# A change to a kernel

A Trainium2 kernel in raw Bass. Each change is traced through the code before it is run; then its result is given, and at the end why.

## The inputs

From the reference program:

~~~python
kernel_name = 'mk_prb_d1_jaxref_r8_0e0523'
~~~

The reference program's inputs, by name, type and shape:

~~~text
L0_attn_x: float32 [32, 256, 128]
L0_attn_Wq: float32 [128, 128]
L0_attn_bq: float32 [128]
L0_attn_Wk: float32 [128, 128]
L0_attn_bk: float32 [128]
L0_attn_Wv: float32 [128, 128]
L0_attn_bv: float32 [128]
L0_attn_Wl: float32 [128, 128]
L0_attn_bl: float32 [128]
L0_attn_Wo: float32 [128, 128]
L0_attn_bo: float32 [128]
L0_ffn_gate_w: float32 [128, 8]
L0_ffn_gate_b: float32 [8]
L0_ffn_w1: float32 [8, 128, 512]
L0_ffn_b1: float32 [8, 512]
L0_ffn_w2: float32 [8, 512, 128]
L0_ffn_b2: float32 [8, 128]
L0_ffn_ln_g: float32 [128]
L0_ffn_ln_b: float32 [128]
~~~

## The kernel

This version passes the check below. Parts that the changes do not touch are left out, as marked.

~~~python
from contextlib import ExitStack
import numpy as np
import concourse.bass as bass
from concourse import mybir
from concourse.alu_op_type import AluOpType as ALU
F32 = mybir.dt.float32
F32R = mybir.dt.float32r
ACT = mybir.ActivationFunctionType
AX = mybir.AxisListType
P = 128
D = 128
SEQ = 256
BLK = 512
T = BLK // P
H = 16
HD = D // H
PL = H // 4
E = 8
FF = 512
FC = FF // P
NCH = E * FC
EPS = 1e-5
TEMP = 0.9
# ... lines 24 to 26 left out
LAG = 8
DVE_CHUNKS = (0, 2, 4, 6)
PSLOTS = 2
UNITS = H
# ... lines 31 to 42 stand in the diff
          ln_g, ln_b, out):
    NB = x.shape[0] * x.shape[1] // BLK
    x_blk = x.rearrange("(b s) (p u) d -> b p s (u d)", s=2, u=2)
    out_blk = out.rearrange("(b s) (p u) d -> b p s (u d)", s=2, u=2)
    with ExitStack() as ctx:
        def sb(name, shape, dt=F32):
            return ctx.enter_context(nc.sbuf_tensor(name, shape, dt))
        def ps(name, shape):
            return ctx.enter_context(nc.psum_tensor(name, shape, F32))
        def sem(name):
            return ctx.enter_context(nc.semaphore(name))
        q_dram = nc.dram_tensor("q_dram", [4, 32, PL, BLK], F32).ap()
        k_dram = nc.dram_tensor("k_dram", [4, 32, PL, BLK], F32).ap()
        m_dram = nc.dram_tensor("m_dram", [4, PL, BLK], F32).ap()
        g_dram = nc.dram_tensor("g_dram", [E, BLK], F32).ap()
        o_dram = nc.dram_tensor("o_dram", [4, 32, PL, BLK], F32).ap()
        w1_hi, w1_lo = sb("w1_hi", [P, NCH, P], F32R), sb("w1_lo", [P, NCH, P], F32R)
        w2_hi, w2_lo = sb("w2_hi", [P, NCH, P], F32R), sb("w2_lo", [P, NCH, P], F32R)
        wq_hi, wq_lo = sb("wq_hi", [P, D], F32R), sb("wq_lo", [P, D], F32R)
        wk_hi, wk_lo = sb("wk_hi", [P, D], F32R), sb("wk_lo", [P, D], F32R)
        wv_hi, wv_lo = sb("wv_hi", [P, D], F32R), sb("wv_lo", [P, D], F32R)
        gw_hi, gw_lo = sb("gw_hi", [P, E], F32R), sb("gw_lo", [P, E], F32R)
# ... lines 65 to 73 left out
        ident = sb("ident", [P, P])
        gw_raw = sb("gw_raw", [P, E])
        before = sb("before", [P, E, E])
        pause = sb("pause", [P, 1])
        half = sb("half", [P, T])
# ... lines 79 to 85 stand in the diff
        mx = sb("mx", [P, T, H])
        mT = sb("mT", [H, BLK], F32R)
        prob = sb("prob", [P, PSLOTS, 2, BLK])
# ... lines 89 to 94 stand in the diff
        gT = sb("gT", [E, BLK])
        G = sb("G", [P, E, BLK])
        h = sb("h", [P, HRING, BLK])
        h_hi, h_lo = sb("h_hi", [P, RING, BLK], F32R), sb("h_lo", [P, RING, BLK], F32R)
# ... lines 99 to 102 left out
        up_ps = ps("up_ps", [P, 2, BLK])
        y_ps = ps("y_ps", [P, 2, BLK])
        s_ps = ps("s_ps", [P, 2, 2, BLK])
        a_ps, b_ps = y_ps[:, 0, :], y_ps[:, 1, :]
# ... lines 107 to 117 stand in the diff
        rstd_ready = sem("rstd_ready")
        xn_ready = sem("xn_ready")
        xres_ready = sem("xres_ready")
        xT_ps_ready = sem("xT_ps_ready")
        xT_step = sem("xT_step")
        qkvg_ps = sem("qkvg_ps")
        strips_set = sem("strips_set")
        strips_stored = sem("strips_stored")
        qk_split = sem("qk_split")
        v_ready = sem("v_ready")
        z_step = sem("z_step")
        keep_step = sem("keep_step")
        qk_stored = sem("qk_stored")
# ... lines 131 to 134 left out
        mT_ready = sem("mT_ready")
        m_stored = sem("m_stored")
        m_loaded = sem("m_loaded")
        exp_done = sem("exp_done")
        av_done = sem("av_done")
        o_out = sem("o_out")
# ... lines 141 to 144 left out
        base_ready = sem("base_ready")
        gexp_ready = sem("gexp_ready")
        gate_step = sem("gate_step")
        gT_ps_ready = sem("gT_ps_ready")
# ... lines 149 to 155 stand in the diff
        split_step = sem("split_step")
        down_done = sem("down_done")
        acc_step = sem("acc_step")
        accT_ps_ready = sem("accT_ps_ready")
        ln2_step = sem("ln2_step")
        rstd2_ready = sem("rstd2_ready")
        fin_step = sem("fin_step")
        out_done = sem("out_done")
        W_SMALL = 16 * 18
        LN1, LN2, ZST, KEEP, GST, NORM = 3, 4, 3, 6, 4, 2
        ACC = 2 * E
        def unit(n):
            return n // 4, n % 2 * 2, n // 2 % 2
        def gelus(b, n):
            return b * (2 * NCH - len(DVE_CHUNKS)) + 2 * (n + 1) - sum(m <= n for m in DVE_CHUNKS)
        def lows(b, n):
            return b * (NCH - len(DVE_CHUNKS)) + n + 1 - sum(m <= n for m in DVE_CHUNKS)
        def split_of(b, n):
# ... lines 174 to 179 stand in the diff
        w2_v = w2.rearrange("e (c p) d -> p (e c) d", p=P)
        halves = [w1_v[:, 0:4, :], w1_v[:, 4:8, :], w2_v[:, 0:16, :], w2_v[:, 16:32, :]]
        block = ctx.enter_context(nc.Block())
        @block.sync
        def _(sp):
            sp.dma_start(x_sb[:, :, :].rearrange("p (s u) d -> p s (u d)", s=2), x_blk[0]).then_inc(x_in, 16)
# ... lines 186 to 191 left out
            def store_qk():
                for dram, t, src in ((q_dram, q_hl, (0, 0, 1)), (k_dram, k_hl, (0, 1, 0))):
                    for c in range(3):
                        sp.dma_start(dram[:, 8 * c:8 * c + 8, :, :].rearrange("j r g n -> (r g) j n"),
                                     t[:, src[c], :].bitcast(F32)).then_inc(qk_stored, 16)
            def load_qk():
                for side, planes in enumerate((slice(0, PL // 2), slice(PL // 2, PL))):
                    for strips, dram in ((Qs, q_dram), (Ks, k_dram)):
                        sp.dma_start(strips[:, planes, :].bitcast(F32),
# ... lines 201 to 235 stand in the diff
                store_o(slice(PL // 2, PL))
# ... lines 237 to 243 stand in the diff
            sp.wait_ge(qk_split, 4)
            store_qk()
            sp.wait_ge(qk_stored, 96)
            sp.wait_ge(strips_stored, 128)
            load_qk()
# ... lines 249 to 255 stand in the diff
            nc.gpsimd.memset(before[:, :, :], 1.0)
            nc.gpsimd.memset(half[:, :], -0.5).then_inc(const_ready, 1)
            pool.wait_ge(const_ready, 1)
            nc.gpsimd.affine_select(out=ident[:, :], in_=ident[:, :], compare_op=ALU.not_equal, fill=1.0,
                                    base=0, pattern=[[-1, P]], channel_multiplier=1).then_inc(const_ready, 1)
            nc.gpsimd.affine_select(out=before[:, :, :], in_=before[:, :, :], compare_op=ALU.is_gt, fill=0.0,
                                    base=0, pattern=[[1, E], [-1, E]], channel_multiplier=0).then_inc(const_ready, 1)
            pool.wait_ge(const_ready, 3)
            def rstd_of(b):
                pool.wait_ge(ln1_step, b * LN1 + 3)
                nc.gpsimd.tensor_tensor(rstd[:, :], vare[:, :], half[:, :], ALU.pow).then_inc(rstd_ready, 1)
            def residual(b, first):
                if not first:
                    pool.wait_ge(base_ready, b)
                pool.wait_ge(x_in, b * 16 + 16)
                nc.gpsimd.tensor_tensor(xres[:, :, :], x_sb[:, :, :], res_bias[:, :].unsqueeze(1).broadcast_to((P, T, D)),
                                        ALU.add).then_inc(xres_ready, 1)
            def low_part(b, n):
                pool.wait_ge(gelu_done, gelus(b, n))
                if n >= RING:
                    pool.wait_ge(down_done, b * NCH + n - RING + 1)
                nc.gpsimd.tensor_tensor(h_lo[:, n % RING, :], h[:, n % HRING, :], h_hi[:, n % RING, :].bitcast(F32),
                                        ALU.subtract).then_inc(lo_done, 1)
# ... lines 279 to 319 stand in the diff
                             (b2_sb[:, :], b2t), (gb_bc[:, :], gate_b.partition_broadcast(P)),
# ... lines 321 to 326 left out
                    act.dma_start(dram[j, 24:32], Ks[0:8, :, :].bitcast(F32)).then_inc(strips_stored, 16)
# ... lines 328 to 334 stand in the diff
                    act.wait_ge(av_done, b * UNITS + n - PSLOTS + 1)
                nc.scalar.activation(prob[:, n % PSLOTS], s_ps[:, n % 2], ACT.Exp, scale=SCALE).then_inc(exp_done, 1)
            def gelu(b, n, stage_free):
                act.wait_ge(up_done, b * NCH + n + 1)
                if n >= HRING:
                    act.wait_ge(*split_of(b, n - HRING))
                nc.scalar.activation(h[:, n % HRING, :], up_ps[:, n % 2, :], ACT.Gelu, bias=b1_sb[:, n:n + 1]).then_inc(gelu_done, 1)
                if n in DVE_CHUNKS:
                    return
                if n == STAGE + 1:
                    act.wait_ge(*stage_free)
# ... lines 346 to 372 stand in the diff
                count = [0]
# ... lines 374 to 403 left out
            def norm_stats(b, src, st, agg, ve, steps, per):
                for t in range(T):
                    last = nc.vector.bn_stats(st[:, t, :], src(t))
# ... lines 407 to 409 left out
                for t in range(T):
                    last = nc.vector.bn_aggr(agg[:, t, :], st[:, t, :])
# ... lines 412 to 414 left out
            def ln1_stats(b):
                dve.wait_ge(x_in, b * 16 + 16)
                norm_stats(b, lambda t: x_sb[:, t, :], stats, mv, vare, ln1_step, LN1)
            def ln1_apply(b):
                dve.wait_ge(rstd_ready, b + 1)
                for t in range(T):
# ... lines 421 to 452 stand in the diff
                nc.vector.tensor_tensor(cmp_b[:, :, :, :], other, mine, ALU.is_gt).then_inc(keep_step, 1)
                dve.wait_ge(keep_step, b * KEEP + 2)
                nc.vector.tensor_tensor(cmp_a[:, :, :, :].rearrange("p t e f -> p t (e f)"),
                                        cmp_a[:, :, :, :].rearrange("p t e f -> p t (e f)"),
                                        before[:, :, :].rearrange("p e f -> p (e f)").unsqueeze(1).broadcast_to((P, T, E * E)),
                                        ALU.mult).then_inc(keep_step, 1)
                dve.wait_ge(keep_step, b * KEEP + 4)
# ... lines 460 to 467 stand in the diff
                g, j, s = unit(n)
                dve.wait_ge(scores_ready, b * 2 * UNITS + n + 1)
                heads = slice(4 * j + g, 4 * j + g + 5, 4)
                nc.vector.tensor_reduce(mx[:, 2 * s:2 * s + 2, heads].rearrange("p u j -> p j u"),
                                        s_ps[:, n % 2].rearrange("p j (u k) -> p j u k", u=2),
                                        axis=AX.X, op=ALU.max).then_inc(max_done, 1)
            def take_mT(b, first):
                dve.wait_ge(mT_ps_ready, b + 1)
                if not first:
                    dve.wait_ge(m_stored, b * 16)
                nc.vector.tensor_copy(mT[:, :], mT_ps).then_inc(mT_ready, 1)
            def gates(b):
                dve.wait_ge(gexp_ready, b + 1)
                nc.vector.tensor_tensor(gexp[:, :, :], gexp[:, :, :], keep[:, :, :], ALU.mult).then_inc(gate_step, 1)
                dve.wait_ge(gate_step, b * GST + 1)
                nc.vector.tensor_reduce(gsum[:, :], gexp[:, :, :], axis=AX.X, op=ALU.add).then_inc(gate_step, 1)
                dve.wait_ge(gate_step, b * GST + 2)
                nc.vector.reciprocal(gsum[:, :], gsum[:, :]).then_inc(gate_step, 1)
                dve.wait_ge(gate_step, b * GST + 3)
                nc.vector.tensor_tensor(gate[:, :, :], gexp[:, :, :], gsum[:, :].unsqueeze(2).broadcast_to((P, T, E)),
                                        ALU.mult).then_inc(gate_step, 1)
            def take_gT(b, first):
# ... lines 490 to 496 stand in the diff
                    dve.wait_ge(o_stored, b * 32)
                nc.vector.tensor_copy(o_sb[:, g, :], up_ps[:, g % 2, :]).then_inc(o_out, 1)
            def attn_norm(b):
                dve.wait_ge(o_loaded, b * 32 + 32)
# ... lines 501 to 510 stand in the diff
                if n == STAGE:
                    dve.wait_ge(*stage_free)
                dve.wait_ge(gelu_done, gelus(b, n))
                nc.vector.tensor_copy(h_hi[:, n % RING, :], h[:, n % HRING, :]).then_inc(split_step, 1)
                dve.wait_ge(split_step, split_of(b, n)[1] - 1)
                nc.vector.tensor_tensor(h_lo[:, n % RING, :], h[:, n % HRING, :], h_hi[:, n % RING, :].bitcast(F32),
                                        ALU.subtract).then_inc(split_step, 1)
            def gate_y(b, e):
                if e == 0:
                    dve.wait_ge(g_loaded, b * 16 + 16)
                dve.wait_ge(down_done, b * NCH + FC * (e + 1))
                if e >= 2:
                    dve.wait_ge(acc_step, b * ACC + 2 * e - 1)
                dst = accT[:, :] if e == 0 else y_g[:, :]
                nc.vector.scalar_tensor_tensor(dst, y_ps[:, e % 2, :], b2_sb[:, e:e + 1], G[:, e, :], ALU.add, ALU.mult).then_inc(acc_step, 1)
            def add_y(b, e):
                if e == 0:
                    return
                dve.wait_ge(acc_step, b * ACC + 2 * e)
                nc.vector.tensor_tensor(accT[:, :], accT[:, :], y_g[:, :], ALU.add).then_inc(acc_step, 2 if e == E - 1 else 1)
# ... lines 531 to 610 stand in the diff
                nc.tensor.matmul(dst, w_hi, m_hi, start=first, stop=False)
                nc.tensor.matmul(dst, w_lo, m_hi, start=False, stop=False)
                return nc.tensor.matmul(dst, w_hi, m_lo, start=False, stop=last)
            def setup():
# ... lines 615 to 617 left out
                nc.tensor.transpose(a_ps[:, D:2 * D], xn[:, 2, :], ident[:, :]).then_inc(setup_pe, 1)
                pe.wait_ge(dve_const, 4)
                nc.tensor.matmul(b_ps[:, 0:D], base[:, 1, :], xres[:, 0, :], start=True, stop=True)
                nc.tensor.matmul(b_ps[:, D:2 * D], base[:, 2, :], xn[:, 3, :], start=True, stop=True)
# ... lines 622 to 650 stand in the diff
                if n == 0:
                    pe.wait_ge(qk_loaded[0], b * 32 + 32)
                if n == UNITS // 2:
                    pe.wait_ge(qk_loaded[1], b * 32 + 32)
                if n >= 2:
                    pe.wait_ge(max_done, b * UNITS + n - 1)
                for u in range(2):
                    for d in range(2):
                        rows = slice(32 * (j + d), 32 * (j + d) + 24)
                        last = nc.tensor.matmul(s_ps[:, n % 2, d, u * SEQ:(u + 1) * SEQ],
# ... lines 661 to 663 left out
            def make_mT(b):
                pe.wait_ge(max_done, b * UNITS + UNITS)
                for t in range(T):
                    last = nc.tensor.transpose(mT_ps[:, t * P:(t + 1) * P], mx[:, t, :], ident[:, :])
                last.then_inc(mT_ps_ready, 1)
            def soft_scores(b, n):
# ... lines 670 to 672 left out
                if n >= 2:
                    pe.wait_ge(exp_done, b * UNITS + n - 1)
                for u in range(2):
                    for d in range(2):
                        rows = slice(32 * (j + d), 32 * (j + d) + 25)
                        last = nc.tensor.matmul(s_ps[:, n % 2, d, u * SEQ:(u + 1) * SEQ],
                                                Ks[rows, g, s * SEQ + u * P:s * SEQ + (u + 1) * P],
                                                Qs[rows, g, s * SEQ:(s + 1) * SEQ], start=True, stop=True)
# ... lines 681 to 688 stand in the diff
                for u in range(2):
                    for d in range(2):
                        rows = slice(32 * (j + d), 32 * (j + d) + 2 * HD)
                        last = nc.tensor.matmul(up_ps[rows, g % 2, s * SEQ:(s + 1) * SEQ], V1[:, 2 * s + u, 4 * (j + d) + g, :],
                                                prob[:, n % PSLOTS, d, u * SEQ:(u + 1) * SEQ], start=u == 0, stop=u == 1)
# ... lines 694 to 701 stand in the diff
                pe.wait_ge(*b_ps_used)
                for t in range(T):
# ... lines 704 to 724 stand in the diff
                              first=c == 0, last=c == FC - 1).then_inc(down_done, 1)
            def make_accT(b):
                pe.wait_ge(acc_step, b * ACC + ACC)
# ... lines 728 to 738 stand in the diff
                for n in range(UNITS):
# ... lines 740 to 791 stand in the diff
    from concourse.bass_utils import run_bass_kernel_spmd as _run
    a = {n: np.ascontiguousarray(v) for n, v in inputs.items()}
    chan = np.arange(D).reshape(4, PL, HD).transpose(2, 1, 0).reshape(-1)
# ... lines 795 to 817 left out
~~~

## The check

Each version is built for the chip and then run in the instruction-level simulator with its race detector on. The run must end, and the outputs must be finite and agree with the reference within bounds. A version can fail by a data race, a semaphore race, a deadlock, NaN or inf, wrong values, a read of memory that it has not written, or a refusal by the build. The simulator fills memory that was never written with NaN and refuses most reads of bytes that still belong to an earlier tile. The race detector takes semaphore waits and drains, with what follows from them, as order. Queue order serves between TensorE's matmuls and transposes, except in the row-tile case below; on another engine it does not order a compute instruction's write after an earlier compute instruction's read, whatever the distance. It also counts as data races, when nothing orders them, two engines on one PSUM bank and 32-partition quadrant, reads included; two matmuls from different row tiles of one tiling mode into one bank and quadrant; and two Pool instructions in which different Q7 cores both read or both write the same 16 partitions, the cores being counted from each operand's start partition. A wait on an engine's compute instruction covers its earlier compute instructions. Most reads of SBUF or PSUM bytes last written under another tensor's name are refused, padding included.

## Change 1, to the kernel above

~~~diff
--- before.py
+++ after.py
@@ -31,12 +31,14 @@
 MAX0 = 10
 NORM_AT = 6
 WO_AT = 10
+STORE_AT = 18
 MT_AT = 28
 STAGE = 6
 DOWN_AT = (-1, -1, -1, 0, 1, 2, 3, 4)
-GT_AT = 1
 ACCT_AT = 6
 XT_AT = 8
+LOGIT_AT = 10
+GEXP_AT = 13
 QK_AT = 11
 UP0_AT = 13
 def build(nc, x, wq, bq, wk, bk, wv, bv, wl, wlp, bl, blp, wo, bo, gate_w, gate_b, w1, b1t, w2, b2t,
@@ -79,7 +81,6 @@
         x_sb = sb("x_sb", [P, T, D])
         stats, mv, vare, rstd = sb("stats", [P, T, 6]), sb("mv", [P, T, 2]), sb("vare", [P, T]), sb("rstd", [P, T])
         xn = sb("xn", [P, T, D])
-        xT_next = sb("xT_next", [P, 2, BLK], F32R)
         xT = sb("xT", [P, 2, BLK], F32R)
         Qs, Ks = sb("Qs", [P, PL, BLK], F32R), sb("Ks", [P, PL, BLK], F32R)
         V1 = sb("V1", [P, T, H, 2 * HD])
@@ -89,6 +90,7 @@
         o_sb = sb("o_sb", [P, PL, BLK])
         num, den = sb("num", [P, BLK]), sb("den", [P, BLK])
         xres, base = sb("xres", [P, T, D]), sb("base", [P, T, D])
+        z0 = sb("z0", [P, T, E])
         z, gexp, gate = sb("z", [P, T, E]), sb("gexp", [P, T, E]), sb("gate", [P, T, E])
         keep, gmax, gsum = sb("keep", [P, T, E]), sb("gmax", [P, T]), sb("gsum", [P, T])
         cmp_a, cmp_b = sb("cmp_a", [P, T, E, E]), sb("cmp_b", [P, T, E, E])
@@ -107,11 +109,10 @@
         mT_ps = s_ps[0:H, 0, 0, :]
         w_in = sem("w_in")
         stage_in = [sem("stage_in0"), sem("stage_in1")]
-        stage_used = sem("stage_used")
+        w_ready = [sem(f"w_ready{n}") for n in range(4)]
         small_ready = sem("small_ready")
         const_ready = sem("const_ready")
         dve_const = sem("dve_const")
-        w_hi_done = sem("w_hi_done")
         setup_pe = sem("setup_pe")
         x_in = sem("x_in")
         ln1_step = sem("ln1_step")
@@ -149,7 +150,6 @@
         gT_ready = sem("gT_ready")
         g_stored = sem("g_stored")
         g_loaded = sem("g_loaded")
-        xT_moved = sem("xT_moved")
         up_done = sem("up_done")
         gelu_done = sem("gelu_done")
         lo_done = sem("lo_done")
@@ -174,6 +174,14 @@
             if n in DVE_CHUNKS:
                 return split_step, b * 2 * len(DVE_CHUNKS) + 2 * DVE_CHUNKS.index(n) + 2
             return lo_done, lows(b, n)
+        def split_w(engine, n):
+            stage = G[:, 4 * (n % 2):4 * (n % 2) + 4, :].rearrange("p a (b c) -> p (a b) c", c=P)
+            hi, lo = ((w1_hi, w1_lo), (w2_hi, w2_lo))[n // 2]
+            at = slice(16 * (n % 2), 16 * (n % 2) + 16)
+            engine.wait_ge(stage_in[n % 2], 16 * (n // 2) + 16)
+            engine.tensor_copy(hi[:, at, :], stage).then_inc(w_ready[n], 1)
+            engine.wait_ge(w_ready[n], 1)
+            engine.tensor_tensor(lo[:, at, :], stage, hi[:, at, :].bitcast(F32), ALU.subtract).then_inc(w_ready[n], 1)
         def has_max_unit(n):
             return MAX0 <= n < MAX0 + UNITS
         w1_v = w1.rearrange("e d f -> d e f")
@@ -201,35 +209,30 @@
                                      dram[:, :, planes, :].rearrange("j r g n -> (j r) g n")).then_inc(qk_loaded[side], 16)
             def store_o(planes):
                 sp.dma_start(o_dram[:, :, planes, :].rearrange("j r g n -> (j r) g n"), o_sb[:, planes, :]).then_inc(o_stored, 16)
-            def block_moves(b, x_next, first=False, last=False):
+            def block_moves(b, x_next=None, first=False):
                 s = (lambda v: v) if isinstance(b, int) else sp.snap
-                w_split, w_qks, w_max = s(b * 4 + 8), s(b * 96 + 192), s(b + 1)
-                w_16, w_scores = s(b * 16 + 16), s(b * 2 * UNITS + 2 * UNITS)
+                w_1, w_16, w_split, w_qks = s(b + 1), s(b * 16 + 16), s(b * 4 + 8), s(b * 96 + 192)
                 w_ohalf, w_olast, w_o2 = s(b * 4 + 2), s(b * 4 + 4), s(b * 32 + 32)
-                w_acc, w_up, w_xt = s(b * ACC), s(b * NCH), s(b * 2 + 2)
-                sp.wait_ge(mT_ready, w_max)
-                sp.dma_start(m_dram.rearrange("j g n -> (j g) n"), mT[:, :].bitcast(F32)).then_inc(m_stored, 16)
-                sp.wait_ge(m_stored, w_16)
-                sp.dma_start(Qs[24:P:32, :, :].bitcast(F32), m_dram).then_inc(m_loaded, 16)
-                sp.wait_ge(xn_ready, w_max)
-                sp.wait_ge(xres_ready, w_max)
-                sp.dma_start(x_sb[:, :, :].rearrange("p (s u) d -> p s (u d)", s=2), x_next).then_inc(x_in, 16)
-                if not first:
-                    sp.wait_ge(up_done, w_up)
-                else:
-                    sp.wait_ge(xT_step, w_xt)
-                sp.dma_start(xT[:, :, :].bitcast(F32), xT_next[:, :, :].bitcast(F32)).then_inc(xT_moved, 16)
-                sp.wait_ge(gT_ready, w_max)
+                w_acc, w_scores = s(b * ACC), s(b * 2 * UNITS + 2 * UNITS)
+                sp.wait_ge(gT_ready, w_1)
                 sp.dma_start(g_dram, gT[:, :]).then_inc(g_stored, 16)
                 sp.wait_ge(g_stored, w_16)
                 if not first:
                     sp.wait_ge(acc_step, w_acc)
                 else:
-                    sp.wait_ge(stage_used, 4)
+                    for n in range(4):
+                        sp.wait_ge(w_ready[n], 2)
                 sp.dma_start(G[:, :, :], g_dram.partition_broadcast(P)).then_inc(g_loaded, 16)
+                if x_next is not None:
+                    sp.wait_ge(xres_ready, w_1)
+                    sp.dma_start(x_sb[:, :, :].rearrange("p (s u) d -> p s (u d)", s=2), x_next).then_inc(x_in, 16)
+                sp.wait_ge(mT_ready, w_1)
+                sp.dma_start(m_dram.rearrange("j g n -> (j g) n"), mT[:, :].bitcast(F32)).then_inc(m_stored, 16)
+                sp.wait_ge(m_stored, w_16)
+                sp.dma_start(Qs[24:P:32, :, :].bitcast(F32), m_dram).then_inc(m_loaded, 16)
                 sp.wait_ge(o_out, w_ohalf)
                 store_o(slice(0, PL // 2))
-                if not last:
+                if x_next is not None:
                     sp.wait_ge(qk_split, w_split)
                     store_qk()
                 sp.wait_ge(o_out, w_olast)
@@ -237,7 +240,7 @@
                 sp.wait_ge(o_stored, w_o2)
                 sp.dma_start(num[:, :], o_dram[:, 0:8, :, :].rearrange("j r g n -> (r g) j n")).then_inc(o_loaded, 16)
                 sp.dma_start(den[:, :], o_dram[:, 8:16, :, :].rearrange("j r g n -> (r g) j n")).then_inc(o_loaded, 16)
-                if not last:
+                if x_next is not None:
                     sp.wait_ge(qk_stored, w_qks)
                     sp.wait_ge(scores_ready, w_scores)
                     load_qk()
@@ -249,7 +252,7 @@
             block_moves(0, x_blk[1], first=True)
             with sp.Fori(0, NB - 2) as i:
                 block_moves(i + 1, x_blk[2:NB][i])
-            block_moves(NB - 1, x_blk[NB - 1], last=True)
+            block_moves(NB - 1)
         @block.gpsimd
         def _(pool):
             nc.gpsimd.memset(ident[:, :], 0.0)
@@ -279,41 +282,33 @@
             def rstd2_of(b):
                 pool.wait_ge(ln2_step, b * LN2 + 3)
                 nc.gpsimd.tensor_tensor(rstd2[:, :], vare2[:, :], half[:, :], ALU.pow).then_inc(rstd2_ready, 1)
-            def result(b):
+            def scale(b):
                 pool.wait_ge(ln2_step, b * LN2 + 4)
                 nc.gpsimd.tensor_tensor(fin[:, :, :], fin[:, :, :], lng_bc[:, :].unsqueeze(1).broadcast_to((P, T, D)),
                                         ALU.mult).then_inc(fin_step, 1)
+            def add_base(b):
+                pool.wait_ge(base_ready, b + 1)
                 pool.wait_ge(fin_step, b * 2 + 1)
                 nc.gpsimd.tensor_tensor(fin[:, :, :], fin[:, :, :], base[:, :, :], ALU.add).then_inc(fin_step, 1)
-            def split_w(n):
-                stage = G[:, 4 * (n % 2):4 * (n % 2) + 4, :].rearrange("p a (b c) -> p (a b) c", c=P)
-                hi, lo = ((w1_hi, w1_lo), (w2_hi, w2_lo))[n // 2]
-                at = slice(16 * (n % 2), 16 * (n % 2) + 16)
-                pool.wait_ge(stage_in[n % 2], 16 * (n // 2) + 16)
-                nc.gpsimd.tensor_copy(hi[:, at, :], stage).then_inc(w_hi_done, 1)
-                pool.wait_ge(w_hi_done, n + 1)
-                nc.gpsimd.tensor_tensor(lo[:, at, :], stage, hi[:, at, :].bitcast(F32), ALU.subtract).then_inc(stage_used, 1)
-            pool.sem_inc(out_done, 16)
-            rstd_of(0)
-            pool.wait_ge(small_ready, 1)
-            residual(0, True)
-            for n in range(4):
-                split_w(n)
-            rstd_of(1)
-            with pool.Fori(0, NB - 1) as i:
+            def turn(b, first):
                 for n in range(NCH):
                     if n not in DVE_CHUNKS:
-                        low_part(i, n)
+                        low_part(b, n)
                     if n == WO_AT + 1:
-                        residual(i + 1, False)
-                rstd_of(i + 2)
-                rstd2_of(i)
-                result(i)
-            for n in range(NCH):
-                if n not in DVE_CHUNKS:
-                    low_part(NB - 1, n)
-            rstd2_of(NB - 1)
-            result(NB - 1)
+                        if not first:
+                            add_base(b - 1)
+                        residual(b, first)
+                rstd_of(b + 1)
+                rstd2_of(b)
+                scale(b)
+            rstd_of(0)
+            for n in (1, 3):
+                split_w(nc.gpsimd, n)
+            pool.wait_ge(small_ready, 1)
+            turn(0, True)
+            with pool.Fori(1, NB) as i:
+                turn(i, False)
+            add_base(NB - 1)
         @block.scalar
         def _(act):
             for dst, src in ((wo_sb[:, :], wo), (gw_raw[:, :], gate_w), (b1_sb[:, :], b1t),
@@ -328,7 +323,7 @@
             act.wait_ge(small_ready, 1)
             def gate_exp(b):
                 act.wait_ge(z_step, b * ZST + 2)
-                nc.scalar.activation(gexp[:, :, :], z[:, :, :], ACT.Exp, scale=1.0 / TEMP).then_inc(gexp_ready, 1)
+                nc.scalar.activation(gexp[:, :, :], z0[:, :, :], ACT.Exp, scale=1.0 / TEMP).then_inc(gexp_ready, 1)
             def softmax_exp(b, n):
                 act.wait_ge(scores_ready, b * 2 * UNITS + UNITS + n + 1)
                 if n >= PSLOTS:
@@ -346,27 +341,28 @@
                 if n >= RING:
                     act.wait_ge(down_done, b * NCH + n - RING + 1)
                 nc.scalar.activation(h_hi[:, n % RING, :], up_ps[:, n % 2, :], ACT.Gelu, bias=b1_sb[:, n:n + 1]).then_inc(gelu_done, 1)
-            def softmax_phase(b):
-                gate_exp(b)
-                for n in range(UNITS):
-                    softmax_exp(b, n)
             def store_out(b):
                 act.wait_ge(fin_step, b * 2 + 2)
                 act.dma_start(out_blk[b], fin[:, :, :].rearrange("p (s u) d -> p s (u d)", s=2)).then_inc(out_done, 16)
+            def turn(b, first):
+                for n in range(NCH):
+                    gelu(b, n, (qk_stored, b * 96 + 96))
+                    if n == STORE_AT and not first:
+                        store_out(b - 1)
+                for n in range(UNITS):
+                    softmax_exp(b, n)
+                    if n == GEXP_AT:
+                        gate_exp(b + 1)
             for n in range(2):
-                act.wait_ge(stage_used, n + 1)
+                act.wait_ge(w_ready[n], 2)
                 act.dma_start(G[:, 4 * n:4 * n + 4, :].rearrange("p a (b c) -> p (a b) c", c=P),
                               halves[2 + n]).then_inc(stage_in[n], 16)
-            softmax_phase(0)
-            with act.Fori(0, NB - 1) as i:
-                for n in range(NCH):
-                    gelu(i, n, (qk_stored, i * 96 + 192))
-                softmax_phase(i + 1)
-                store_out(i)
-            for n in range(NCH):
-                gelu(NB - 1, n, (qk_split, NB * 4 + 4))
+            gate_exp(0)
+            turn(0, True)
+            with act.Fori(1, NB) as i:
+                turn(i, False)
             store_out(NB - 1)
-            act.wait_ge(out_done, 16 * NB + 16)
+            act.wait_ge(out_done, 16 * NB)
         @block.vector
         def _(dve):
             def setup():
@@ -421,32 +417,33 @@
                     last = nc.vector.tensor_scalar(xn[:, t, :], x_sb[:, t, :], mv[:, t, 0:1], rstd[:, t:t + 1],
                                                    ALU.subtract, ALU.mult)
                 last.then_inc(xn_ready, 1)
-            def take_xT(b, first):
+            def take_xT(b):
                 dve.wait_ge(xT_ps_ready, b + 1)
-                if not first:
-                    dve.wait_ge(xT_moved, b * 16)
-                nc.vector.tensor_copy(xT_next[:, 0, :], b_ps).then_inc(xT_step, 1)
+                nc.vector.tensor_copy(xT[:, 0, :], b_ps).then_inc(xT_step, 1)
                 dve.wait_ge(xT_step, b * 2 + 1)
-                nc.vector.tensor_tensor(xT_next[:, 1, :], b_ps, xT_next[:, 0, :].bitcast(F32),
-                                        ALU.subtract).then_inc(xT_step, 1)
+                nc.vector.tensor_tensor(xT[:, 1, :], b_ps, xT[:, 0, :].bitcast(F32), ALU.subtract).then_inc(xT_step, 1)
             def split_qk(b):
                 for m, (ps_, bias, hl) in enumerate(((a_ps, cols[:, 0:1], q_hl), (b_ps, cols[:, 3:4], k_hl))):
-                    dve.wait_ge(qkvg_ps, b * 4 + m + 1)
+                    dve.wait_ge(qkvg_ps, b * 4 + m + 2)
                     nc.vector.tensor_scalar(hl[:, 0, :], ps_, bias, None, ALU.add).then_inc(qk_split, 1)
                     dve.wait_ge(qk_split, b * 4 + 2 * m + 1)
                     nc.vector.scalar_tensor_tensor(hl[:, 1, :], ps_, bias, hl[:, 0, :].bitcast(F32), ALU.add,
                                                    ALU.subtract).then_inc(qk_split, 1)
-            def take_v(b, first):
-                dve.wait_ge(qkvg_ps, b * 4 + 3)
+            def take_v(b):
+                dve.wait_ge(qkvg_ps, b * 4 + 4)
                 nc.vector.tensor_tensor(V1[:, :, :, 0:HD], a_ps.rearrange("p (t h d) -> p t h d", t=T, h=H),
                                         v_bias[:, :].rearrange("p (h d) -> p h d", h=H).unsqueeze(1).broadcast_to((P, T, H, HD)),
                                         ALU.add).then_inc(v_ready, 1)
             def take_logits(b):
-                dve.wait_ge(qkvg_ps, b * 4 + 4)
+                dve.wait_ge(qkvg_ps, b * 4 + 1)
                 nc.vector.tensor_tensor(z[:, :, :], b_ps[:, 0:T * E].rearrange("p (t e) -> p t e", t=T),
                                         gb_bc[:, :].unsqueeze(1).broadcast_to((P, T, E)), ALU.add).then_inc(z_step, 1)
                 dve.wait_ge(z_step, b * ZST + 1)
                 nc.vector.tensor_reduce(gmax[:, :], z[:, :, :], axis=AX.X, op=ALU.max).then_inc(keep_step, 1)
+                dve.wait_ge(keep_step, b * KEEP + 1)
+                nc.vector.tensor_tensor(z0[:, :, :], z[:, :, :], gmax[:, :].unsqueeze(2).broadcast_to((P, T, E)),
+                                        ALU.subtract).then_inc(z_step, 1)
+            def rank(b):
                 mine = z[:, :, :].unsqueeze(3).broadcast_to((P, T, E, E))
                 other = z[:, :, :].unsqueeze(2).broadcast_to((P, T, E, E))
                 nc.vector.tensor_tensor(cmp_a[:, :, :, :], other, mine, ALU.is_equal).then_inc(keep_step, 1)
@@ -460,8 +457,6 @@
                 nc.vector.tensor_tensor(cmp_a[:, :, :, :], cmp_a[:, :, :, :], cmp_b[:, :, :, :], ALU.add).then_inc(keep_step, 1)
                 dve.wait_ge(keep_step, b * KEEP + 5)
                 nc.vector.tensor_reduce(keep[:, :, :], cmp_a[:, :, :, :], axis=AX.X, op=ALU.add).then_inc(keep_step, 1)
-                nc.vector.tensor_tensor(z[:, :, :], z[:, :, :], gmax[:, :].unsqueeze(2).broadcast_to((P, T, E)),
-                                        ALU.subtract).then_inc(z_step, 1)
                 dve.wait_ge(keep_step, b * KEEP + 6)
                 nc.vector.tensor_scalar(keep[:, :, :], keep[:, :, :], 1.5, None, ALU.is_lt).then_inc(z_step, 1)
             def take_max(b, n):
@@ -490,7 +485,7 @@
                 dve.wait_ge(gT_ps_ready, b + 1)
                 if not first:
                     dve.wait_ge(g_stored, b * 16)
-                nc.vector.tensor_copy(gT[:, :], up_ps[0:E, 1, :]).then_inc(gT_ready, 1)
+                nc.vector.tensor_copy(gT[:, :], b_ps[0:E, :]).then_inc(gT_ready, 1)
             def take_o(b, g, first):
                 dve.wait_ge(av_done, b * UNITS + 4 * g + 4)
                 if g == 0 and not first:
@@ -501,10 +496,10 @@
                 nc.vector.reciprocal(den[:, :], den[:, :]).then_inc(norm_step, 1)
                 dve.wait_ge(norm_step, b * NORM + 1)
                 nc.vector.tensor_tensor(num[:, :], num[:, :], den[:, :], ALU.mult).then_inc(norm_step, 1)
-            def attn_add(b):
+            def attn_add(b, base_used):
                 dve.wait_ge(wo_ps_ready, b + 1)
                 dve.wait_ge(xres_ready, b + 1)
-                dve.wait_ge(lo_done, lows(b, 1))
+                dve.wait_ge(*base_used)
                 nc.vector.tensor_tensor(base[:, :, :], b_ps.rearrange("p (t d) -> p t d", t=T), xres[:, :, :],
                                         ALU.add).then_inc(base_ready, 1)
             def split_h(b, n, stage_free):
@@ -531,80 +526,66 @@
             def ln2_stats(b):
                 dve.wait_ge(accT_ps_ready, b + 1)
                 norm_stats(b, lambda t: a_ps[:, t * D:(t + 1) * D], stats2, mv2, vare2, ln2_step, LN2)
-            def ln2_apply(b):
+            def ln2_apply(b, first):
                 dve.wait_ge(rstd2_ready, b + 1)
-                dve.wait_ge(out_done, b * 16 + 16)
+                if not first:
+                    dve.wait_ge(out_done, b * 16)
                 for t in range(T):
                     last = nc.vector.tensor_scalar(fin[:, t, :], a_ps[:, t * D:(t + 1) * D], mv2[:, t, 0:1],
                                                    rstd2[:, t:t + 1], ALU.subtract, ALU.mult)
                 last.then_inc(ln2_step, 1)
+            def turn(b, first):
+                for n in range(NCH):
+                    if n == 1:
+                        take_v(b)
+                        take_gT(b, first)
+                    if n in DVE_CHUNKS:
+                        split_h(b, n, (qk_stored, b * 96 + 96))
+                    if n == NORM_AT and not first:
+                        attn_norm(b - 1)
+                    if n == WO_AT and not first:
+                        attn_add(b - 1, (lo_done, lows(b, 1)))
+                    if n > LAG and (n - LAG) % FC == 0:
+                        gate_y(b, (n - LAG) // FC - 1)
+                    if has_max_unit(n):
+                        take_max(b, n - MAX0)
+                    if n > LAG and (n - LAG) % FC == 0:
+                        add_y(b, (n - LAG) // FC - 1)
+                    if n == MT_AT:
+                        take_mT(b, first)
+                for e in (E - 3, E - 2):
+                    gate_y(b, e)
+                    add_y(b, e)
+                ln1_stats(b + 1)
+                take_o(b, 0, first)
+                gate_y(b, E - 1)
+                add_y(b, E - 1)
+                ln1_apply(b + 1)
+                ln2_stats(b)
+                take_o(b, 1, first)
+                ln2_apply(b, first)
+                take_xT(b + 1)
+                take_o(b, 2, first)
+                take_logits(b + 1)
+                split_qk(b + 1)
+                take_o(b, 3, first)
+                rank(b + 1)
+                gates(b + 1)
             ln1_stats(0)
+            split_w(nc.vector, 0)
             setup()
             ln1_apply(0)
-            take_xT(0, True)
+            take_xT(0)
+            take_logits(0)
             split_qk(0)
-            take_v(0, True)
-            take_logits(0)
-            for n in range(UNITS):
-                take_max(0, n)
-            take_mT(0, True)
+            rank(0)
             gates(0)
-            take_gT(0, True)
-            ln1_stats(1)
-            ln1_apply(1)
-            take_o(0, 0, True)
-            take_o(0, 1, True)
-            take_xT(1, False)
-            take_o(0, 2, True)
-            split_qk(1)
-            take_o(0, 3, True)
-            with dve.Fori(0, NB - 1) as i:
-                for n in range(NCH):
-                    if n == 1:
-                        take_v(i + 1, False)
-                        take_logits(i + 1)
-                    if n in DVE_CHUNKS:
-                        split_h(i, n, (qk_stored, i * 96 + 192))
-                    if n == NORM_AT:
-                        attn_norm(i)
-                    if n == WO_AT:
-                        attn_add(i)
-                    if n > LAG and (n - LAG) % FC == 0:
-                        gate_y(i, (n - LAG) // FC - 1)
-                    if has_max_unit(n):
-                        take_max(i + 1, n - MAX0)
-                    if n > LAG and (n - LAG) % FC == 0:
-                        add_y(i, (n - LAG) // FC - 1)
-                    if n == MT_AT:
-                        take_mT(i + 1, False)
-                gate_y(i, E - 3)
-                add_y(i, E - 3)
-                gates(i + 1)
-                gate_y(i, E - 2)
-                add_y(i, E - 2)
-                take_gT(i + 1, False)
-                ln1_stats(i + 2)
-                take_o(i + 1, 0, False)
-                gate_y(i, E - 1)
-                add_y(i, E - 1)
-                ln1_apply(i + 2)
-                ln2_stats(i)
-                take_o(i + 1, 1, False)
-                ln2_apply(i)
-                take_xT(i + 2, False)
-                take_o(i + 1, 2, False)
-                split_qk(i + 2)
-                take_o(i + 1, 3, False)
-            last_b = NB - 1
-            for n in DVE_CHUNKS:
-                split_h(last_b, n, (qk_split, NB * 4 + 4))
-            attn_norm(last_b)
-            attn_add(last_b)
-            for e in range(E):
-                gate_y(last_b, e)
-                add_y(last_b, e)
-            ln2_stats(last_b)
-            ln2_apply(last_b)
+            split_w(nc.vector, 2)
+            turn(0, True)
+            with dve.Fori(1, NB) as i:
+                turn(i, False)
+            attn_norm(NB - 1)
+            attn_add(NB - 1, (fin_step, 2 * NB - 1))
         @block.tensor
         def _(pe):
             def split_product(dst, w_hi, w_lo, m_hi, m_lo, first=True, last=True):
@@ -622,29 +603,28 @@
                 nc.tensor.matmul(b_ps[:, 2 * D:3 * D], base[:, 0, :], xn[:, 3, :], start=True, stop=True)
                 nc.tensor.matmul(b_ps[:, 3 * D:3 * D + 1], xres[:, 0, :], cols[:, 1:2], start=True, stop=True).then_inc(setup_pe, 1)
                 pe.wait_ge(small_ready, 1)
-            def make_xT(b, b_ps_used=None):
-                if b_ps_used is not None:
-                    pe.wait_ge(*b_ps_used)
+            def make_xT(b):
                 pe.wait_ge(xn_ready, b + 1)
                 for t in range(T):
                     last = nc.tensor.transpose(b_ps[:, t * P:(t + 1) * P], xn[:, t, :], ident[:, :])
                 last.then_inc(xT_ps_ready, 1)
+            def make_logits(b):
+                pe.wait_ge(xT_step, b * 2 + 2)
+                for t in range(T):
+                    tok = slice(t * P, (t + 1) * P)
+                    last = split_product(b_ps[:, t * E:(t + 1) * E], xT[:, 0, tok], xT[:, 1, tok], gw_hi[:, :], gw_lo[:, :])
+                last.then_inc(qkvg_ps, 1)
             def make_qk(b, a_ps_used=None):
-                pe.wait_ge(xT_step, b * 2 + 2)
                 if a_ps_used is not None:
                     pe.wait_ge(*a_ps_used)
-                split_product(a_ps, wq_hi[:, :], wq_lo[:, :], xT_next[:, 0, :], xT_next[:, 1, :]).then_inc(qkvg_ps, 1)
-                split_product(b_ps, wk_hi[:, :], wk_lo[:, :], xT_next[:, 0, :], xT_next[:, 1, :]).then_inc(qkvg_ps, 1)
-            def make_v_logits(b):
+                split_product(a_ps, wq_hi[:, :], wq_lo[:, :], xT[:, 0, :], xT[:, 1, :]).then_inc(qkvg_ps, 1)
+                pe.wait_ge(z_step, b * ZST + 1)
+                split_product(b_ps, wk_hi[:, :], wk_lo[:, :], xT[:, 0, :], xT[:, 1, :]).then_inc(qkvg_ps, 1)
+            def make_v(b):
                 pe.wait_ge(qk_split, b * 4 + 2)
                 for t in range(T):
                     tok = slice(t * P, (t + 1) * P)
-                    last = split_product(a_ps[:, tok], xT_next[:, 0, tok], xT_next[:, 1, tok], wv_hi[:, :], wv_lo[:, :])
-                last.then_inc(qkvg_ps, 1)
-                pe.wait_ge(qk_split, b * 4 + 4)
-                for t in range(T):
-                    tok = slice(t * P, (t + 1) * P)
-                    last = split_product(b_ps[:, t * E:(t + 1) * E], xT_next[:, 0, tok], xT_next[:, 1, tok], gw_hi[:, :], gw_lo[:, :])
+                    last = split_product(a_ps[:, tok], xT[:, 0, tok], xT[:, 1, tok], wv_hi[:, :], wv_lo[:, :])
                 last.then_inc(qkvg_ps, 1)
             def max_scores(b, n):
                 g, j, s = unit(n)
@@ -681,8 +661,6 @@
                 last.then_inc(scores_ready, 1)
             def weigh(b, n):
                 g, j, s = unit(n)
-                if n == 4:
-                    pe.wait_ge(gT_ready, b + 1)
                 if n % 4 == 0 and g >= 2:
                     pe.wait_ge(o_out, b * PL + g - 1)
                 pe.wait_ge(exp_done, b * UNITS + n + 1)
@@ -694,8 +672,9 @@
                 last.then_inc(av_done, 1)
             def make_gT(b):
                 pe.wait_ge(gate_step, b * GST + 4)
-                for t in range(T):
-                    last = nc.tensor.transpose(up_ps[0:E, 1, t * P:(t + 1) * P], gate[:, t, :], ident[:, :])
+                pe.wait_ge(qk_split, b * 4 + 4)
+                for t in range(T):
+                    last = nc.tensor.transpose(b_ps[0:E, t * P:(t + 1) * P], gate[:, t, :], ident[:, :])
                 last.then_inc(gT_ps_ready, 1)
             def attn_out(b, b_ps_used):
                 pe.wait_ge(norm_step, b * NORM + 2)
@@ -704,21 +683,19 @@
                     last = nc.tensor.matmul(b_ps[:, t * D:(t + 1) * D], num[:, t * P:(t + 1) * P], wo_sb[:, :],
                                             start=True, stop=True)
                 last.then_inc(wo_ps_ready, 1)
-            def up(b, n):
-                if n == 0:
-                    pe.wait_ge(xT_moved, b * 16 + 16)
-                if n < 2:
-                    pe.wait_ge(o_out, b * PL + PL - 1 + n)
-                else:
+            def up(b, n, bank_free=None):
+                if bank_free is not None:
+                    pe.wait_ge(*bank_free)
+                elif n >= 2:
                     pe.wait_ge(gelu_done, gelus(b, n - 2))
                 split_product(up_ps[:, n % 2, :], w1_hi[:, n, :], w1_lo[:, n, :], xT[:, 0, :], xT[:, 1, :]).then_inc(up_done, 1)
-            def down(b, n, a_ps_used=None):
+            def down(b, n, first):
                 e, c = n // FC, n % FC
                 pe.wait_ge(*split_of(b, n))
                 if n == 0:
-                    pe.wait_ge(*a_ps_used)
+                    pe.wait_ge(v_ready, b + 1)
                 if c == 0 and e == 1:
-                    pe.wait_ge(base_ready, b + 1)
+                    pe.wait_ge(*((gT_ready, 1) if first else (base_ready, b)))
                 if c == 0 and e >= 2:
                     pe.wait_ge(acc_step, b * ACC + max(1, 2 * (e - 2)))
                 split_product(y_ps[:, e % 2, :], w2_hi[:, n, :], w2_lo[:, n, :], h_hi[:, n % RING, :], h_lo[:, n % RING, :],
@@ -728,11 +705,30 @@
                 for t in range(T):
                     last = nc.tensor.transpose(a_ps[:, t * D:(t + 1) * D], accT[:, t * P:(t + 1) * P], ident[:, :])
                 last.then_inc(accT_ps_ready, 1)
-            def softmax_phase(b, former=None):
+            def turn(b, first):
                 def deferred(n):
                     for m, at in enumerate(DOWN_AT):
-                        if at == n and former is not None:
-                            down(former, NCH - LAG + m)
+                        if at == n:
+                            down(b, NCH - LAG + m, first)
+                for n in range(NCH):
+                    if first and n == NCH // 2:
+                        pe.wait_ge(w_ready[1], 2)
+                    if n == 1:
+                        up(b, n, None if first else (o_out, b * PL))
+                        make_v(b)
+                        make_gT(b)
+                    elif n > 1:
+                        up(b, n)
+                    if has_max_unit(n):
+                        max_scores(b, n - MAX0)
+                    if first and n in (LAG, LAG + NCH // 2):
+                        pe.wait_ge(w_ready[2 + (n - LAG) // (NCH // 2)], 2)
+                    if n >= LAG:
+                        down(b, n - LAG, first)
+                    if n == WO_AT and not first:
+                        attn_out(b - 1, (gT_ready, b + 1))
+                    if n == MT_AT:
+                        make_mT(b)
                 deferred(-1)
                 soft_scores(b, 0)
                 soft_scores(b, 1)
@@ -740,52 +736,27 @@
                     if n + 2 < UNITS:
                         soft_scores(b, n + 2)
                     weigh(b, n)
-                    if n == GT_AT:
-                        make_gT(b)
                     deferred(n)
-                    if former is not None and n == ACCT_AT:
-                        make_accT(former)
+                    if n == ACCT_AT:
+                        make_accT(b)
                     if n == XT_AT:
-                        make_xT(b + 1, (z_step, 1) if former is None else None)
+                        make_xT(b + 1)
+                    if n == LOGIT_AT:
+                        make_logits(b + 1)
                     if n == QK_AT:
-                        make_qk(b + 1, (v_ready, 1) if former is None else (ln2_step, former * LN2 + LN2))
+                        make_qk(b + 1, (ln2_step, b * LN2 + LN2))
                     if n == UP0_AT:
-                        if former is None:
-                            pe.wait_ge(stage_used, 4)
-                        up(b, 0)
+                        up(b + 1, 0, (o_out, b * PL + PL - 1))
             setup()
             make_xT(0)
+            make_logits(0)
             make_qk(0)
-            make_v_logits(0)
-            for n in range(UNITS):
-                max_scores(0, n)
-            make_mT(0)
-            softmax_phase(0)
-            with pe.Fori(0, NB - 1) as i:
-                for n in range(NCH):
-                    if n > 0:
-                        up(i, n)
-                    if n == 1:
-                        make_v_logits(i + 1)
-                    if has_max_unit(n):
-                        max_scores(i + 1, n - MAX0)
-                    if n >= LAG:
-                        down(i, n - LAG, (v_ready, i + 2))
-                    if n == WO_AT:
-                        attn_out(i, (z_step, i * ZST + ZST + 1))
-                    if n == MT_AT:
-                        make_mT(i + 1)
-                softmax_phase(i + 1, i)
-            for n in range(NCH):
-                if n > 0:
-                    up(NB - 1, n)
-                if n == WO_AT:
-                    attn_out(NB - 1, (qk_split, NB * 4 + 4))
-                if n >= LAG:
-                    down(NB - 1, n - LAG, (qk_split, NB * 4 + 2))
-            for n in range(NCH - LAG, NCH):
-                down(NB - 1, n)
-            make_accT(NB - 1)
+            pe.wait_ge(w_ready[0], 2)
+            up(0, 0)
+            turn(0, True)
+            with pe.Fori(1, NB) as i:
+                turn(i, False)
+            attn_out(NB - 1, (qk_split, NB * 4 + 4))
 def kernel(**inputs):
     import concourse.bacc as _bacc
     from concourse import mybir as _mybir
~~~

### Trace

1. The diff, hunk by hunk.
 - Constants: STORE_AT=18, LOGIT_AT=10 and GEXP_AT=13 are added, and GT_AT goes.
 - Buffers: `xT_next` goes (4 KiB per partition) and `z0` [P,T,E] comes (128 bytes).
 - Semaphores: `stage_used`, `w_hi_done` and `xT_moved` go; `w_ready[0..3]` come.
 - `split_w` now serves both Pool (1, 3) and DVE (0, 2).
 - SP: new order in `block_moves`, with g first, then x, then m. The last block has no x load.
 - Pool: `turn`, with `add_base` moved one turn later.
 - ACT: `turn`, with `store_out(b-1)` at chunk 18 and `gate_exp(b+1)` after exp 13.
 - DVE: `take_xT` writes `xT`; logits come first in the qkvg count; `rank` is separate; gT comes from `b_ps`.
 - PE: `make_logits`, `make_gT`, `up` and `down` get new waits, in one `turn`.

2. The turn count at the last block. `turn(b)` runs for b = 0 and for 1..NB-1, and each turn does `ln1_stats(b+1)`, so turn NB-1 does `ln1_stats(NB)`, which waits `x_in >= NB*16+16`. SP issues x_blk[0] before the loop, then one load each in `block_moves(0)` (x_blk[1]), in the loop for b = 1..NB-2 (x_blk[2:NB][i]), and none in `block_moves(NB-1)`. Does x_in reach (NB+1)*16? Loads are 1 + 1 + (NB-2) = NB, hence x_in ends at 16*NB.
 In the old code `block_moves(NB-1, x_blk[NB-1], last=True)` made the extra load, giving NB+1, and the old DVE loop reached `ln1_stats(i+2)` = NB at i = NB-2. The new code needs index NB too.

3. Is the DVE wait really for index NB? `with dve.Fori(1, NB) as i: turn(i, False)`. If Fori's end is exclusive, i = NB-1 last. The SP line `sp.Fori(0, NB - 2)` indexes `x_blk[2:NB][i]`, which has NB-2 entries, so the end is exclusive. In `turn(NB-1)`, `ln1_stats(b + 1)` gives `dve.wait_ge(x_in, NB*16 + 16)`. Its body is printed unchanged: `dve.wait_ge(x_in, b * 16 + 16)`. With b = NB this is 16*NB+16, against 16*NB available.

4. Can another instruction raise x_in? The x_in increments printed are the opening SP load and the one in `block_moves`. Lines 186 to 191 after the opening load are left out; they are unchanged, and an extra x_in increment there would have changed the old count: `ln1_stats(0)` waits 16 and must mean x_blk[0], and `residual(0)` likewise. If a second increment sat there, the old x_in waits would have been met one load early and raced with x_blk[1]. So no spare increment is hidden.

5. Which SP call makes the load? The calls are `block_moves(0, x_blk[1], first=True)`, the loop with `x_blk[2:NB][i]`, and `block_moves(NB - 1)` with `x_next=None`. `if x_next is not None:` skips the x DMA. Load for index b+1 is issued in block_moves(b). For b = NB-2 that is i = NB-3, x_blk[NB-1], x_in = 16*NB. The wait for 16*NB+16 therefore has no source.

6. Is the whole tail consistent with stopping there? DVE after `ln1_stats(NB)` still owes `take_o(NB-1, 0..3)`, `gate_y(NB-1, 7)`, `ln2_stats(NB-1)` and `attn_norm(NB-1)`. SP waits `o_out >= (NB-1)*4+2`, which those give, so SP's store stops. PE's `make_accT(NB-1)` waits `acc_step`, whose last adds come after `ln1_stats`. ACT's last `store_out(NB-1)` waits fin_step. All of these depend on DVE in order, and a DVE wait blocks its queue.

7. Does anything fail earlier? Setup first. ACT issues stages 2 and 3 once `w_ready[0]` and `w_ready[1]` are 2. DVE raises `w_ready[0]` by `split_w(0)` before `setup()`, and Pool raises `w_ready[1]` at its own start after `rstd_of(0)`. Pool then waits `stage_in[1] >= 32`, given by ACT after both. ACT reaches that after `small_ready`, which the omitted setup lines of DVE raise. DVE's `split_w(0)` needs only stage_in[0], loaded as before. DVE `setup()` follows, and `ln1_apply(0)` needs rstd_ready from Pool. No cycle shows. Each w_ready semaphore has a single incrementing engine, and the count 1 then 2 is ordered by the wait.

8. PSUM banks in turn 0. `make_logits(0)` writes b_ps after `xT_step >= 2`, when DVE has read b_ps. The K product waits `z_step >= b*3+1`, the read of the logits. `make_gT` waits `qk_split >= b*4+4` before writing b_ps, and down of expert 1 waits `gT_ready` >= 1 in the first turn. In later turns `attn_out` waits `gT_ready >= b+1`, and expert 1 waits `base_ready >= b`. `down(b,0)` waits `v_ready >= b+1`, so a_ps is free. These close.
 For `xT`, `take_xT(b+1)` overwrites what `up(b, 31)` read. It waits `xT_ps_ready >= b+2`, and PE issues the transposes of `make_xT(b+1)` after `up(b,31)` and `make_v(b)`; a wait on a PE compute instruction covers the earlier ones.

9. The gate path. ACT's `gate_exp(b+1)` waits `z_step >= (b+1)*3+2`, raised by `take_logits(b+1)`. DVE does that after `take_o(b,2)`, which needs `av_done` 12 of the turn, thus exps 0..11; exp 13 comes before the wait. PE's `make_logits` comes after weigh(10), and the K product follows weigh(11). `take_o(b,3)` needs weigh(15), so exps 14 and 15, after gate_exp. `split_qk` before it needs `qkvg_ps` up to 3, given at weigh(11). No cycle. z_step goes 1, 2, 3 per block and keep_step 1..6, as ZST=3 and KEEP=6 ask. The gexp write by `gate_exp(b+1)` follows z0, which DVE writes after `gates(b)`, which precedes it by a turn; `make_gT(b)` reads only gate.

10. The first store and m order. `take_mT(b)` waits `m_stored >= b*16`, which block_moves(b-1) gives. SP's `gT_ready >= b+1` comes at DVE chunk 1 of turn b. The x load waits `xres_ready >= b+1` only; the DVE reads of x_sb in `ln1_apply(b)` precede gT_ready(b) on the DVE queue, so `sp.wait_ge(gT_ready, w_1)` covers them. G is rewritten after `acc_step >= b*ACC`. This closes for every turn up to the last.

11. Forecast. Earlier turns show nothing unordered. In turn NB-1, on every schedule, DVE waits for x_in = 16*NB+16 while only NB loads of 16 exist. Could Fori or the last call supply the load? Step 5 shows it cannot. DVE stays there, `o_out`, `acc_step` and `fin_step` stop, and SP, PE, Pool and ACT stop behind it. The expected first failure is a hang. The remaining doubt is whether an unprinted early fault or a hidden extra x_in increment changes this.

Verdict before the run: it deadlocks (chance of passing: 5 in 100).

### Result

The version failed with a data race.

~~~text
RaceCondition: Single-core race (core 0)
READ(keep) without proper synchronization with prior op WRITE(keep) which is DVE instruction #47, but this READ is only synchronized with DVE instructions through #46.
Prior Instruction I-1241 : DVE TensorScalarPtr wait:S[keep_step]>=6 out=[dt.float32@keep_set:[[32, 128], [1, 32]]] in=[dt.float32@keep_set:[[32, 128], [1, 32]], 1.5] op0=AluOpType.is_lt reverse0=False op1=AluOpType.bypass reverse1=False apply_transpose=False is_tensor_scalar_addr=False is_scalar_tensor_tensor=False is_tensor_tensor_scan=False negate_second_output=False  update:S[z_step]++1
Current Instruction I-1243 : DVE TensorTensor wait:S[gexp_ready]>=1 out=[dt.float32@gexp_set:[[32, 128], [1, 32]]] in=[dt.float32@gexp_set:[[32, 128], [1, 32]], dt.float32@keep_set:[[32, 128], [1, 32]]] op=AluOpType.mult  update:S[gate_step]++1
~~~

## Trying a fix

The message names DVE #47, the `is_lt` that writes `keep` and raises `z_step`; the reader, `gates`' multiply, is ordered only through #46. Before block 0 its sole wait is `gexp_ready >= 1`. `gate_exp` waits `z_step >= 2`, raised by the `z0` subtraction, and `is_lt` gives count 3. The old order ran `take_max` and `take_mT` in between; the change puts `rank` directly before `gates`, so only `keep_step >= 6` remains, covering #46. `gates` must wait `z_step` at `b * ZST + 3`; putting that wait on the DVE leaves the exp free to overlap `rank`. Steps 2 to 5 also hold: `ln1_stats(NB)` needs load NB + 1, so `block_moves(NB - 1)` must load x again while skipping the Q and K moves.

~~~diff
--- before.py
+++ after.py
@@ -210,5 +210,5 @@
             def store_o(planes):
                 sp.dma_start(o_dram[:, :, planes, :].rearrange("j r g n -> (j r) g n"), o_sb[:, planes, :]).then_inc(o_stored, 16)
-            def block_moves(b, x_next=None, first=False):
+            def block_moves(b, x_next, first=False, last=False):
                 s = (lambda v: v) if isinstance(b, int) else sp.snap
                 w_1, w_16, w_split, w_qks = s(b + 1), s(b * 16 + 16), s(b * 4 + 8), s(b * 96 + 192)
@@ -224,7 +224,6 @@
                         sp.wait_ge(w_ready[n], 2)
                 sp.dma_start(G[:, :, :], g_dram.partition_broadcast(P)).then_inc(g_loaded, 16)
-                if x_next is not None:
-                    sp.wait_ge(xres_ready, w_1)
-                    sp.dma_start(x_sb[:, :, :].rearrange("p (s u) d -> p s (u d)", s=2), x_next).then_inc(x_in, 16)
+                sp.wait_ge(xres_ready, w_1)
+                sp.dma_start(x_sb[:, :, :].rearrange("p (s u) d -> p s (u d)", s=2), x_next).then_inc(x_in, 16)
                 sp.wait_ge(mT_ready, w_1)
                 sp.dma_start(m_dram.rearrange("j g n -> (j g) n"), mT[:, :].bitcast(F32)).then_inc(m_stored, 16)
@@ -233,5 +232,5 @@
                 sp.wait_ge(o_out, w_ohalf)
                 store_o(slice(0, PL // 2))
-                if x_next is not None:
+                if not last:
                     sp.wait_ge(qk_split, w_split)
                     store_qk()
@@ -241,5 +240,5 @@
                 sp.dma_start(num[:, :], o_dram[:, 0:8, :, :].rearrange("j r g n -> (r g) j n")).then_inc(o_loaded, 16)
                 sp.dma_start(den[:, :], o_dram[:, 8:16, :, :].rearrange("j r g n -> (r g) j n")).then_inc(o_loaded, 16)
-                if x_next is not None:
+                if not last:
                     sp.wait_ge(qk_stored, w_qks)
                     sp.wait_ge(scores_ready, w_scores)
@@ -253,5 +252,5 @@
             with sp.Fori(0, NB - 2) as i:
                 block_moves(i + 1, x_blk[2:NB][i])
-            block_moves(NB - 1)
+            block_moves(NB - 1, x_blk[NB - 1], last=True)
         @block.gpsimd
         def _(pool):
@@ -474,4 +473,5 @@
             def gates(b):
                 dve.wait_ge(gexp_ready, b + 1)
+                dve.wait_ge(z_step, b * ZST + 3)
                 nc.vector.tensor_tensor(gexp[:, :, :], gexp[:, :, :], keep[:, :, :], ALU.mult).then_inc(gate_step, 1)
                 dve.wait_ge(gate_step, b * GST + 1)
~~~

The new wait counts exactly the third `z_step` increment of the block, already issued on the DVE, so it orders the `keep` read and cannot deadlock. The restored load brings `x_in` to 16 * NB + 16, and its waits on `gT_ready` and `xres_ready` cover both readers of `x_sb`. The computation on the repeated block is never stored out. The remaining risk is another same-engine order lost in the reordering, or one resting on left-out lines. Chance of passing: 77 in 100.

The patched version passed the check.

The patched version passed the check; it was not run on a chip. The `z_step` wait cures the race by waiting for the write of `keep` itself. The load in the last `block_moves` was not tested alone, so the run does not prove that it was needed; the count of `x_in` does, provided that the left-out lines 186 to 191 do not raise `x_in`, as step 4 argues. It gives up the change's dropping of that load, and nothing else. No printed place shows the same slip.

## Why change 1 failed

In the kernel before the change `gates` lacked the wait too. `take_mT` protected it: it waits `mT_ps_ready`, PE waits all of `max_done` before that, and those DVE instructions come after the `is_lt`.

The rule is in the check, and in the Trainium skill's Vector engine page, by which the DRAIN does not make a same-engine read-after-write safe; it reports stale reads measured on trn2. A chip could therefore take a stale `keep`; this kernel's case is not run.

For the second fault the rule is arithmetic: a wait for a count above all the increments that the program issues never ends.

The trace in hindsight. Step 9 went wrong. It counted "z_step goes 1, 2, 3 per block" and traced `gate_exp`, but never asked who waits for value 3. It noted that `make_gT(b)` "reads only gate" and passed over the read of `keep` in `gates`. Step 11 then said "Earlier turns show nothing unordered", which is false at block 0. The diff prints `rank(0)` directly above `gates(0)`, while the removed lines show the `take_max` loop and `take_mT(0, True)` between `take_logits(0)` and `gates(0)`.

The count in steps 2 to 5 holds. The hang itself was not run, since the race at block 0 was reported first and the patched version mends both. The kernel before the change does not have it: its `block_moves(NB - 1, x_blk[NB - 1], last=True)` loads `x_sb` once more, and the patched version restores that call. The forecast of a hang named a real fault, but not the first one to show.

To carry over. When a change removes or moves work between a DVE write and a later DVE read of it, find which wait covered the pair through that work, and check that the remaining waits reach the writing instruction itself.
